# A change to a kernel

A Trainium2 kernel in raw Bass. Each change is traced through the code before it is run; then its result is given, and at the end why.

## The inputs

From the reference program:

~~~python
kernel_name = 'mk_adaln_ffn_d1_seqx_r2_54912a'
_drawn_inputs = setup_inputs
def setup_inputs(seed: int=0):
    np.random.seed(seed)
    _w = jnp.asarray
    def _rec_inputs():
        import jax
        import jax.numpy as jnp
        _rk = jax.random.key(seed)
        x = -7.109e-05 + 0.9999 * jax.random.normal(jax.random.fold_in(_rk, 1), (8, 512, 512), jnp.float32)
        _lenS = 512 - jax.random.randint(jax.random.fold_in(_rk, 7), (8,), 0, max(1, 512 // 4) + 1, jnp.int32)
        _lenS2 = 512 - jax.random.randint(jax.random.fold_in(_rk, 8), (8,), 0, max(1, 512 // 4) + 1, jnp.int32)
        cond_512 = 0.0061147 + 1.02565 * jax.random.normal(jax.random.fold_in(_rk, 11), (8, 256), jnp.float32)
        return (x, cond_512)
    x, cond_512 = _rec_inputs()
    def _L0_cond_setup():
        import jax, jax.numpy as jnp
        import numpy as np
        W_DIM = 256
        CLAMP = 256.0
        key = jax.random.key(seed)
        ks = jax.random.split(key, 6)
        B, L, C = (8, 4096, 512)
        return {'x': jax.random.normal(ks[0], (B, L, C), dtype=jnp.float32), 'w': jax.random.normal(ks[1], (B, W_DIM), dtype=jnp.float32), 'weight': jax.random.normal(ks[2], (C, C), dtype=jnp.float32), 'bias': jax.random.normal(ks[3], (C,), dtype=jnp.float32), 'affine_w': jax.random.normal(ks[4], (C, W_DIM), dtype=jnp.float32), 'affine_b': jnp.ones((C,), dtype=jnp.float32)}
    _L0_cond_all = _L0_cond_setup()
    _L0_cond_in = {k: v for k, v in _L0_cond_all.items() if k in ('weight', 'bias', 'affine_w', 'affine_b')}
    del _L0_cond_all
    def _L0_ffn_setup():
        import jax, jax.numpy as jnp
        import numpy as np
        from math import ceil
        CAPACITY_FACTOR = 2.0
        MIN_CAPACITY = 4
        key = jax.random.key(seed)
        ks = jax.random.split(key, 4)
        B, S, D, Di, E = (4, 1024, 512, 2048, 8)
        x = jax.random.normal(ks[0], (B, S, D), dtype=jnp.float32)
        Wr = jax.random.normal(ks[1], (D, E), dtype=jnp.float32) * D ** (-0.5)
        W1 = jax.random.normal(ks[2], (E, D, Di), dtype=jnp.float32) * D ** (-0.5)
        b1 = jnp.zeros((E, Di), dtype=jnp.float32)
        W2 = jax.random.normal(ks[3], (E, Di, D), dtype=jnp.float32) * Di ** (-0.5)
        b2 = jnp.zeros((E, D), dtype=jnp.float32)
        return {'x': x, 'Wr': Wr, 'W1': W1, 'b1': b1, 'W2': W2, 'b2': b2}
    _L0_ffn_all = _L0_ffn_setup()
    _L0_ffn_in = {k: v for k, v in _L0_ffn_all.items() if k in ('Wr', 'W1', 'b1', 'W2', 'b2')}
    del _L0_ffn_all
    return {'x': x, 'cond_512': cond_512, 'L0_cond_weight': _L0_cond_in['weight'], 'L0_cond_bias': _L0_cond_in['bias'], 'L0_cond_affine_w': _L0_cond_in['affine_w'], 'L0_cond_affine_b': _L0_cond_in['affine_b'], 'L0_ffn_Wr': _L0_ffn_in['Wr'], 'L0_ffn_W1': _L0_ffn_in['W1'], 'L0_ffn_b1': _L0_ffn_in['b1'], 'L0_ffn_W2': _L0_ffn_in['W2'], 'L0_ffn_b2': _L0_ffn_in['b2']}
def setup_inputs(seed=0):
    import zlib
    import numpy as np
    out = dict(_drawn_inputs(seed))
    spreads = {'L0_cond_affine_b': (1.0, 0.2), 'L0_ffn_b1': (0.0, 0.272), 'L0_ffn_b2': (0.0, 0.1)}
    factors = {}
    for name, (base, spread) in spreads.items():
        noise = np.random.default_rng([zlib.crc32(name.encode()), seed]).standard_normal(out[name].shape)
        drawn = base * np.exp(spread * noise) if base else spread * noise
        out[name] = jnp.asarray(drawn.astype(out[name].dtype))
    for name, factor in factors.items():
        out[name] = (out[name] * factor).astype(out[name].dtype)
    return out
~~~

## The kernel

This version passes the check below. Parts that the changes do not touch are left out, as marked.

~~~python
import concourse.bass as bass
from concourse import mybir
from contextlib import ExitStack
def adaln_moe_kernel(nc, xT, x, condT, WT, biasT, affWT, affbT, WrT, W1, b1T, W2, b2, out):
    f32 = mybir.dt.float32
    f32r = mybir.dt.float32r
    bf16 = mybir.dt.bfloat16
    i32 = mybir.dt.int32
    u32 = mybir.dt.uint32
    u16 = mybir.dt.uint16
    ALU = mybir.AluOpType
    ACT = mybir.ActivationFunctionType
    AX = mybir.AxisListType
    NB = 8
    NT = 32
    E = 8
    K = 1024
    NU = 2 * E
    NJ = 16
    NBLK = NU * NJ
    CLAMP = 256.0
    y_d = nc.dram_tensor("y_rows", (NT * 128, 1024), u16, kind="Internal").ap()
    ctx = ExitStack()
    with ctx:
        def sb(name, shape, dt):
            return ctx.enter_context(nc.sbuf_tensor(name, shape, dt))
        def sem(name):
            return ctx.enter_context(nc.semaphore(name))
        R = sb("Rraw", [128, NJ, 1024], f32)
        W1S = sb("W1S", [128, 3, 2, 512], f32r)
        W2S = sb("W2S", [128, 3, 2, 512], f32r)
        XT = sb("XT", [128, 2, 2, 4, 512], f32r)
        HS = sb("HS", [128, 3, 2, 512], f32r)
        HF = sb("HF", [128, 2, 512], f32)
        XR = sb("XR", [128, 4, 1024], u16)
        XU = sb("XU", [128, 4, 8, 128], u16)
        XF = sb("XF", [128, 2, 512], f32)
        YH = sb("YH", [128, 4, 512], f32r)
        YL = sb("YL", [128, 4, 512], f32r)
        OB = sb("OB", [128, 4, 512], f32)
        B2 = sb("B2", [128, 2, 512], f32)
        OH = sb("OH", [128, 2, 8, 128], bf16)
        RH = sb("RH", [128, 5, NT, 8], bf16)
        V = sb("V", [128, 5, NT, 8], bf16)
        HM = sb("HM", [128, NT, 8], bf16)
        S = sb("S", [128, NT, E], f32)
        S2 = sb("S2", [128, 256], f32)
        slo = sb("slo", [128, NT, E], i32)
        shi = sb("shi", [128, NT, E], i32)
        ident = sb("ident", [128, 128], f32)
        io128 = sb("io128", [128, 128], f32)
        BO = sb("BO", [128, 128], bf16)
        TRI = sb("TRI", [128, 128], bf16)
        b1 = sb("b1", [128, E * NJ], f32)
# ... lines 55 to 67 stand in the diff
        dv = sb("dv", [128, 4, NB], f32)
        dsq = sb("dsq", [128, 4, NB], f32)
        dr = sb("dr", [128, 4, NB], f32)
        de = sb("de", [128, 4, NB], f32)
# ... lines 72 to 78 stand in the diff
        rs = sb("rs", [128, 4], f32)
        def slot2(s):
            return R[:, s:s + 2, :].rearrange("p s n -> p (s n)").rearrange("p (c n) -> p c n", c=4)
        XB = [slot2(14), slot2(12)]
        YT = [slot2(10), slot2(8)]
        WTraw = slot2(6)
        WSQ = slot2(4)
        AWT = R[:, 2, :].rearrange("p (k n) -> p k n", k=2)
        sg = R[:, 3, 0:256]
        se = R[:, 3, 256:512]
        mg = R[:, 3, 512:768]
        me = R[:, 3, 768:1024]
        sa = YH[:, 0, 0:256]
        sbq = YH[:, 1, 0:256]
        junk = R[:, 4, 512:768]
        sr = R[:, 5, 0:256]
        sr2 = R[:, 5, 256:512]
        sli = sb("sli", [128, NT * E], i32)
        Jt = sb("Jt", [128, 128], i32)
        Jm = sb("Jm", [128, 128], i32)
        BBt = ctx.enter_context(nc.psum_tensor("BBt", [128, 4, 512], f32))
        Pt = ctx.enter_context(nc.psum_tensor("Pt", [128, 4, 512], f32))
# ... lines 101 to 113 stand in the diff
            return XF[:, n % 2, :].bitcast(u16).rearrange("p (n h) -> p n h", h=2)
        def asf(ap):
            return ap.bitcast(f32)
        s_c = {n: sem(f"s_c_{n}") for n in ("aff", "small", "bias", "b1")}
        s_wt = [sem(f"s_wt{c}") for c in range(4)]
        s_x0 = [sem(f"s_x0{c}") for c in range(4)]
        s_x = [sem(f"s_x{i}") for i in range(2)]
        s_id = sem("s_id")
        s_cst = sem("s_cst")
# ... lines 123 to 135 left out
        s_cl = sem("s_cl")
        s_yh = sem("s_yh")
        s_yl = sem("s_yl")
        s_wr = sem("s_wr")
        s_idr = sem("s_idr")
# ... lines 141 to 151 stand in the diff
        s_hm = sem("s_hm")
        s_yd = [sem(f"s_yd{i}") for i in range(4)]
        s_o0 = sem("s_o0")
        s_s2t = sem("s_s2t")
        s_s2 = sem("s_s2")
        s_cnt = sem("s_cnt")
        s_pc = sem("s_pc")
        s_rr = sem("s_rr")
        s_off = sem("s_off")
# ... lines 161 to 163 left out
        s_v = sem("s_v")
        s_p = sem("s_p")
# ... lines 166 to 170 left out
        s_raw = [sem(f"s_raw{j}") for j in range(NJ)]
# ... lines 172 to 176 left out
        s_B = sem("s_B")
        s_Bt = sem("s_Bt")
        s_g = sem("s_g")
        s_hl = sem("s_hl")
        s_ev = sem("s_ev")
        s_ob = sem("s_ob")
        s_sc = sem("s_sc")
        s_gat = [sem(f"s_gat{i}") for i in range(4)]
        s_xh = sem("s_xh")
        s_xl = sem("s_xl")
# ... lines 187 to 189 left out
        def _(eng):
# ... lines 191 to 198 left out
            eng.dma_start(wr[:, :, :], WrT).then_inc(s_c["small"], 16)
            eng.dma_start(b1[:, :], b1T).then_inc(s_c["b1"], 16)
            def load_w(e, j):
                eng.dma_start(R[:, j, 0:512], W1[e, j]).then_inc(s_raw[j], 16)
                eng.dma_start(R[:, j, 512:1024], W2[e, j]).then_inc(s_raw[j], 16)
            def load_b2(e):
                eng.dma_start(B2[:, e % 2, :], b2[e:e + 1, :].broadcast_to([128, 512])).then_inc(s_b2[e % 2], 16)
            load_w(0, 0)
# ... lines 207 to 234 stand in the diff
                    eng.wait_ge(s_gat[t], 16 * (u + 1))
                    if u:
                        eng.wait_ge(s_it, n + 1)
                        eng.wait_ge(s_il, n + 1)
                    eng.dma_start_transpose(XU[:, t, :, :], XR[:, t, :]).then_inc(s_xt[t], 16)
            transposes(0)
            for j in range(3, 6):
                load_w(0, j)
            for u in range(NU):
                if u + 1 < NU:
                    transposes(u + 1)
                if u % 2 and u + 1 < NU:
                    e = (u + 1) // 2
                    for j in range(NJ):
                        eng.wait_ge(s_w2h, 16 * u + j + 1)
                        eng.wait_ge(s_w2l, 16 * u + j + 1)
                        load_w(e, j)
                        if e >= 2 and j == 4:
                            eng.wait_ge(s_ev, 8 * (e - 1))
                            load_b2(e)
            for i in range(4):
                eng.wait_ge(s_yd[i], 16 * 8)
            eng.wait_ge(s_sc, 64 * NU)
        @block.gpsimd
        def _(eng):
            eng.memset(ident[:, :], 0.0).then_inc(s_p, 1)
            eng.wait_ge(s_p, 1)
            eng.affine_select(out=ident[:, :], in_=ident[:, :], compare_op=ALU.not_equal, fill=1.0,
                              base=0, pattern=[[-1, 128]], channel_multiplier=1).then_inc(s_id, 1)
            eng.memset(gtab[:, :], 0.0).then_inc(s_cst, 1)
            eng.iota(io128[:, :], pattern=[[1, 128]], base=0, channel_multiplier=0,
                     allow_small_or_imprecise_dtypes=True).then_inc(s_cst, 1)
            eng.iota(Jt[:, :], pattern=[[1, 128]], base=128, channel_multiplier=-1).then_inc(s_cst, 1)
            eng.iota(V[:, 0, :, :], pattern=[[0, 256]], base=0, channel_multiplier=1,
# ... lines 269 to 285 stand in the diff
            eng.tensor_tensor(RH[:, :, :, :], V[:, :, :, 0:1].broadcast_to([128, 5, NT, 8]),
                              HM[:, None, :, :].broadcast_to([128, 5, NT, 8]), ALU.mult).then_inc(s_R, 1)
            def gather(u):
                eng.wait_ge(s_idx, u // 2 + 1)
                for t in range(4):
# ... lines 291 to 293 left out
                    eng.indirect_dma_start(
                        XR[:, t, :], None, y_d[:, :],
                        bass.IndirectOffsetOnAxis(idx[:, u // 2, c:c + 1], 0),
                        bounds_check=NT * 128 - 1, oob_is_err=True).then_inc(s_gat[t], 16)
            def scatter(u):
# ... lines 299 to 302 left out
                for t in range(4):
                    c = 4 * (u % 2) + t
                    eng.wait_ge(s_ob, 4 * u + t + 1)
                    eng.indirect_dma_start(
                        out[:, :], bass.IndirectOffsetOnAxis(idx[:, u // 2, c:c + 1], 0),
                        OB[:, t, :], None,
                        bounds_check=NT * 128 - 1, oob_is_err=True,
                        compute_op=ALU.add).then_inc(s_sc, 16)
            for i in range(4):
                eng.wait_ge(s_yd[i], 16 * 8)
# ... lines 313 to 316 left out
            for u in range(NU):
                scatter(u)
                if u + 2 < NU:
                    gather(u + 2)
        @block.scalar
        def _(eng):
            def xm_hi(b):
# ... lines 324 to 326 left out
                for c in range(4):
                    eng.activation(XT[:, b % 2, 0, c, :], XB[b % 2][:, c, :], ACT.Copy,
                                   scale=sty[:, c, b:b + 1]).then_inc(s_xmh, 1)
            def evac(b, o):
                eng.wait_ge(s_cp, 4 * b + o + 1)
                if b >= 2:
                    eng.wait_ge(s_yl, 4 * (b - 1))
                eng.activation(YT[b % 2][:, o, :], BB[o][:, :], ACT.Identity,
# ... lines 335 to 357 stand in the diff
                eng.wait_ge(s_sty, 1)
                eng.wait_ge(s_x0[c], 16)
                eng.activation(XT[:, 0, 0, c, :], XB[0][:, c, :], ACT.Copy,
                               scale=sty[:, c, 0:1]).then_inc(s_xmh, 1)
# ... lines 362 to 397 stand in the diff
                if i >= 3:
                    eng.wait_ge(s_A, i - 2)
                elif i < 3:
                    eng.wait_ge(s_cp, 4 * NB)
                eng.activation(W1S[:, i % 3, 0, :], R[:, j, 0:512], ACT.Copy).then_inc(s_w1h, 1)
            def w2_hi(i):
                j = i % NJ
                eng.wait_ge(s_raw[j], 32 * (i // 32 + 1))
                if i >= 3:
                    eng.wait_ge(s_B, i - 2)
                eng.activation(W2S[:, i % 3, 0, :], R[:, j, 512:1024], ACT.Copy).then_inc(s_w2h, 1)
            def x_upper(u, t):
                n = 4 * u + t
                eng.wait_ge(s_xt[t], 16 * (u + 1))
                if n >= 2:
                    eng.wait_ge(s_xl, n - 1)
                eng.activation(halves(n)[:, :, 1], XU[:, t, 0:4, :].rearrange("p c n -> p (c n)"),
                               ACT.Copy).then_inc(s_it, 1)
            def x_hi(u, t):
# ... lines 417 to 419 left out
                if u >= 2:
                    eng.wait_ge(s_A, NJ * (u - 1))
                eng.activation(XT[:, u % 2, 0, :, 128 * t:128 * t + 128],
                               XF[:, n % 2, :].rearrange("p (c n) -> p c n", c=4), ACT.Copy).then_inc(s_xh, 1)
            eng.wait_ge(s_cst, 5)
# ... lines 425 to 430 left out
            for i in range(NBLK):
# ... lines 432 to 437 left out
                bias = b1[:, (i // 32) * NJ + i % NJ:(i // 32) * NJ + i % NJ + 1]
                if i == 0:
                    eng.wait_ge(s_c["b1"], 16)
                eng.activation(HF[:, i % 2, :], AB[i % 2][:, :], ACT.Gelu, bias=bias)
                eng.activation(HS[:, i % 3, 0, :], AB[i % 2][:, :], ACT.Gelu, bias=bias).then_inc(s_g, 1)
                u, j = i // NJ, i % NJ
                if u + 1 < NU and j in (6, 8, 10, 12):
                    x_upper(u + 1, (j - 6) // 2)
                if u + 1 < NU and j in (7, 9, 11, 13):
                    x_hi(u + 1, (j - 7) // 2)
        @block.vector
        def _(eng):
            chain = [0]
            def link(ins):
                chain[0] += 1
                ins.then_inc(s_v, 1)
                eng.wait_ge(s_v, chain[0])
            eng.wait_ge(s_c["aff"], 48)
            eng.wait_ge(s_sp, 1)
            link(eng.scalar_tensor_tensor(sty[:, :, :], IB[:, 0:32].rearrange("p (c b) -> p c b", c=4), 1.0 / 16.0,
                                          affb[:, :, None].broadcast_to([128, 4, NB]), ALU.mult, ALU.add))
            eng.tensor_tensor(sty2[:, :, :], sty[:, :, :], sty[:, :, :], ALU.mult).then_inc(s_sty, 1)
            def xm_lo_chunk(b, c):
                eng.wait_ge(s_xmh, 4 * b + c + 1)
                eng.scalar_tensor_tensor(XT[:, b % 2, 1, c, :], XB[b % 2][:, c, :], sty[:, c, b:b + 1],
                                         asf(XT[:, b % 2, 0, c, :]), ALU.mult, ALU.subtract).then_inc(s_xml, 1)
            for c in range(4):
                eng.wait_ge(s_wt[c], 16)
                eng.wait_ge(s_wth, c + 1)
                eng.tensor_tensor(wt(1, c), WTraw[:, c, :], asf(wt(0, c)), ALU.subtract).then_inc(s_wtl, 1)
# ... lines 468 to 474 left out
            eng.tensor_scalar(dv[:, :, :], TB[:, 0:32].rearrange("p (c b) -> p c b", c=4), 1e-8, None,
                              ALU.add).then_inc(s_dvv, 1)
            eng.wait_ge(s_dsq, 1)
            link(eng.reciprocal(dr[:, :, :], dsq[:, :, :]))
            link(eng.tensor_tensor(de[:, :, :], dv[:, :, :], dr[:, :, :], ALU.mult))
            link(eng.tensor_tensor(de[:, :, :], de[:, :, :], dr[:, :, :], ALU.mult))
# ... lines 481 to 522 stand in the diff
                link(eng.reciprocal(rs[:, :], sm[:, :]))
                eng.tensor_tensor(S[:, 4 * q:4 * q + 4, :], ex[:, :, :],
# ... lines 525 to 560 stand in the diff
                eng.tensor_scalar(mg[:, q], S2[:, q], thr, None, ALU.is_gt, ALU.add, accum_out=r1[:, h:h + 1])
                last = eng.tensor_scalar(me[:, q], S2[:, q], thr, None, ALU.is_equal, ALU.add,
                                         accum_out=r1[:, 2 + h:3 + h])
            last.then_inc(s_rr, 1)
            eng.wait_ge(s_rr, 1)
            for h in range(2):
                q = slice(128 * h, 128 * h + 128)
                eng.tensor_tensor_scan(sg[:, q], mg[:, q], mg[:, q], 0.0, ALU.add, ALU.max)
                last = eng.tensor_tensor_scan(se[:, q], me[:, q], me[:, q], 0.0, ALU.add, ALU.max)
            link(last)
# ... lines 571 to 581 stand in the diff
            def build_rhs(e):
                if e:
                    eng.wait_ge(s_im, 4 * e)
                eng.tensor_tensor(HM[:, :, :], shi[:, :, e:e + 1].broadcast_to([128, NT, 8]),
                                  io128[:, None, 0:8].broadcast_to([128, NT, 8]), ALU.is_equal).then_inc(s_hm, 1)
# ... lines 587 to 589 left out
                eng.tensor_tensor(RH[:, :, :, :], V[:, :, :, e:e + 1].broadcast_to([128, 5, NT, 8]),
                                  HM[:, None, :, :].broadcast_to([128, 5, NT, 8]), ALU.mult).then_inc(s_R, 1)
            def build_oh(e, q):
# ... lines 593 to 595 left out
                eng.tensor_tensor(OH[:, n % 2, :, :],
                                  slo[:, 8 * q:8 * q + 8, e:e + 1].broadcast_to([128, 8, 128]),
                                  io128[:, None, :].broadcast_to([128, 8, 128]), ALU.is_equal).then_inc(s_oh, 1)
            def finish_idx(e):
                eng.wait_ge(s_im, 4 * e + 4)
                v = IB[:, 0:40].rearrange("p (v h) -> p h v", v=5)
                with nc.allow_low_precision(reason="token numbers below 4096 are exact"):
                    eng.tensor_reduce(idx[:, e, :], v[:, :, 0:2], AX.X, ALU.add).then_inc(s_idx, 1)
                eng.tensor_reduce(G[:, e, :], v[:, :, 2:5], AX.X, ALU.add).then_inc(s_imc, 1)
# ... lines 605 to 608 left out
            def w1_lo(i):
                eng.wait_ge(s_w1h, i + 1)
                eng.tensor_tensor(W1S[:, i % 3, 1, :], R[:, i % NJ, 0:512], asf(W1S[:, i % 3, 0, :]),
                                  ALU.subtract).then_inc(s_w1l, 1)
            def w2_lo(i):
                eng.wait_ge(s_w2h, i + 1)
                eng.tensor_tensor(W2S[:, i % 3, 1, :], R[:, i % NJ, 512:1024], asf(W2S[:, i % 3, 0, :]),
                                  ALU.subtract).then_inc(s_w2l, 1)
            def x_lower(u, t):
                n = 4 * u + t
                eng.wait_ge(s_xt[t], 16 * (u + 1))
                if n >= 2:
                    eng.wait_ge(s_xh, n - 1)
                    eng.wait_ge(s_xl, n - 1)
                eng.tensor_copy(halves(n)[:, :, 0], XU[:, t, 4:8, :].rearrange("p c n -> p (c n)")).then_inc(s_il, 1)
            def x_lo(u, t):
                n = 4 * u + t
                eng.wait_ge(s_xh, n + 1)
                q = slice(128 * t, 128 * t + 128)
                eng.tensor_tensor(XT[:, u % 2, 1, :, q], XF[:, n % 2, :].rearrange("p (c n) -> p c n", c=4),
                                  asf(XT[:, u % 2, 0, :, q]), ALU.subtract).then_inc(s_xl, 1)
            def evac_add(u):
                e = u // 2
                eng.wait_ge(s_b2[e % 2], 16 * (e // 2 + 1))
# ... lines 633 to 647 stand in the diff
                x_lower(0, t)
                x_lo(0, t)
            for i in range(NBLK + 2):
                if i + 2 < NBLK:
                    w1_lo(i + 2)
                if i < NBLK:
                    w2_lo(i)
                    eng.wait_ge(s_g, i + 1)
                    eng.tensor_tensor(HS[:, i % 3, 1, :], HF[:, i % 2, :], asf(HS[:, i % 3, 0, :]),
                                      ALU.subtract).then_inc(s_hl, 1)
                u, j = i // NJ, i % NJ
# ... lines 659 to 667 stand in the diff
                    x_lo(u + 1, (j - 7) // 2)
                if u % 2 == 0 and u + 2 < NU:
                    e = u // 2 + 1
                    if j == 3:
                        build_rhs(e)
# ... lines 673 to 677 left out
        def _(eng):
            mm = nc.tensor.matmul
            eng.wait_ge(s_c["aff"], 48)
            for c in range(4):
                for k in range(2):
                    last = mm(IB[:, 8 * c:8 * c + 8], AWT[:, k, 128 * c:128 * c + 128], cT[:, k, :],
                              start=(k == 0), stop=(k == 1))
            last.then_inc(s_sp, 1)
            def demod():
                eng.wait_ge(s_sty, 1)
                eng.wait_ge(s_wsq, 1)
                for o in range(4):
                    for c in range(4):
                        last = mm(TB[:, 8 * o:8 * o + 8], WSQ[:, c, 128 * o:128 * o + 128], sty2[:, c, :],
                                  start=(c == 0), stop=(c == 3))
                last.then_inc(s_dp, 1)
            def cond(b, o, cs):
                if b and cs[0] == 0:
                    eng.wait_ge(s_ce, 4 * (b - 1) + o + 1)
                for c in cs:
# ... lines 698 to 700 left out
                    for n, (a, d) in enumerate(((0, 0), (0, 1), (1, 0))):
                        last = mm(BB[o][:, :], wt(a, c)[:, 128 * o:128 * o + 128], XT[:, b % 2, d, c, :],
                                  start=(c == 0 and n == 0), stop=(c == 3 and n == 2))
                if cs[-1] == 3:
                    last.then_inc(s_cp, 1)
            def cond0():
                for c in range(4):
# ... lines 708 to 710 left out
                    for o in range(4):
                        for n, (a, d) in enumerate(((0, 0), (0, 1), (1, 0))):
                            last = mm(BB[o][:, :], wt(a, c)[:, 128 * o:128 * o + 128], XT[:, 0, d, c, :],
                                      start=(c == 0 and n == 0), stop=(c == 3 and n == 2))
                        if c == 3:
# ... lines 716 to 771 stand in the diff
                if q == 0:
# ... lines 773 to 781 stand in the diff
                    last = mm(IB[:, 0:40].rearrange("p (v h) -> p v h", v=5), OH[:, (4 * e + q) % 2, k, :],
                              RH[:, :, t, :], start=(t == 0), stop=(t == NT - 1))
                last.then_inc(s_im, 1)
            def A(i):
                u = i // NJ
                if i % NJ == 0:
                    eng.wait_ge(s_xh, 4 * u + 4)
                    eng.wait_ge(s_xl, 4 * u + 4)
                if i >= 2:
                    eng.wait_ge(s_g, i - 1)
                eng.wait_ge(s_w1h, i + 1)
                eng.wait_ge(s_w1l, i + 1)
                for c in range(4):
                    for n, (a, d) in enumerate(((0, 0), (0, 1), (1, 0))):
# ... lines 796 to 812 stand in the diff
                eng.wait_ge(s_w2h, i + 1)
                eng.wait_ge(s_w2l, i + 1)
                eng.wait_ge(s_g, i + 1)
                eng.wait_ge(s_hl, i + 1)
                for t in range(4):
                    if j == 0 and u:
                        eng.wait_ge(s_ev, 4 * (u - 1) + t + 1)
# ... lines 820 to 837 stand in the diff
                u, j = i // NJ, i % NJ
                if u % 2 == 0 and u + 2 < NU and j in (5, 7, 9, 11):
                    lists(u // 2 + 1, (j - 5) // 2)
                if i >= 2:
                    B(i - 2)
# ... lines 843 to 875 left out
~~~

## The check

Each version is built for the chip and then run in the instruction-level simulator with its race detector on. The run must end, and the outputs must be finite and agree with the reference within bounds. A version can fail by a data race, a semaphore race, a deadlock, NaN or inf, wrong values, a read of memory that it has not written, or a refusal by the build. The simulator fills memory that was never written with NaN and refuses most reads of bytes that still belong to an earlier tile. The race detector takes semaphore waits and drains, with what follows from them, as order. Queue order serves between TensorE's matmuls and transposes, except in the row-tile case below; on another engine it does not order a compute instruction's write after an earlier compute instruction's read, whatever the distance. It also counts as data races, when nothing orders them, two engines on one PSUM bank and 32-partition quadrant, reads included; two matmuls from different row tiles of one tiling mode into one bank and quadrant; and two Pool instructions in which different Q7 cores both read or both write the same 16 partitions, the cores being counted from each operand's start partition. A wait on an engine's compute instruction covers its earlier compute instructions. Most reads of SBUF or PSUM bytes last written under another tensor's name are refused, padding included.

## Change 1, to the kernel above

~~~diff
--- before.py
+++ after.py
@@ -55,13 +55,20 @@
         idx = sb("idx", [128, E, 8], u32)
         G = sb("G", [128, E, 8], f32)
         cand = sb("cand", [128, 1], i32)
-        mbit = sb("mbit", [128, 1], i32)
+        clo = sb("clo", [128, 1], i32)
+        chi = sb("chi", [128, 1], i32)
         cnt = sb("cnt", [128, 1], bf16)
         r1 = sb("r1", [128, 4], bf16)
         affb = sb("affb", [128, 4], f32)
         biasc = sb("biasc", [128, 4], f32)
         wr = sb("wr", [128, 4, E], f32)
-        IW = sb("IW", [128, 4, 128 + 2 * E], f32r)
+        IR = sb("IR", [128, 128], f32r)
+        RW = sb("RW", [128, 4, 2 * E], f32r)
+        L1 = sb("L1", [2 * E, 512], f32)
+        PS = sb("PS", [2 * E, E], f32)
+        BOS = sb("BOS", [128, 128], bf16)
+        KR = sb("KR", [1, 128], bf16)
+        KC = sb("KC", [1, 2], bf16)
         cT = sb("cT", [128, 2, NB], f32)
         sty = sb("sty", [128, 4, NB], f32)
         sty2 = sb("sty2", [128, 4, NB], f32)
@@ -72,7 +79,6 @@
         dco = sb("dco", [128, 4, NB], f32)
         gtab = sb("gtab", [128, 2], f32)
         mx = sb("mx", [128, 4], f32)
-        l0 = sb("l0", [128, 4, E], f32)
         lg = sb("lg", [128, 4, E], f32)
         ex = sb("ex", [128, 4, E], f32)
         sm = sb("sm", [128, 4], f32)
@@ -101,13 +107,12 @@
         BB = [BBt[:, i, :] for i in range(4)]
         TB, IB = Pt[:, 0, :], Pt[:, 1, :]
         AB = [Pt[:, 2, :], Pt[:, 3, :]]
-        def rpair(t):
-            if t < NT - 3:
-                return Pt[:, 2 * (t % 2):2 * (t % 2) + 2, :]
-            return (BBt[:, 0:2, :], BBt[:, 2:4, :], Pt[:, 0:2, :])[t - (NT - 3)]
-        def rwords(t):
-            v = rpair(t)[:, :, 0:288].rearrange("p a (c n) -> p a c n", c=2)[:, :, :, 0:128]
-            return v.bitcast(u16).rearrange("p a c (n h) -> p a c n h", h=2)
+        YP = [R[:, 4:6, :].rearrange("p s n -> p (s n)").bitcast(u16).rearrange("p (t k n) -> p t k n", t=4, k=8),
+              XU[:, :, :, :]]
+        def planes(b, h, c):
+            return YP[b % 2][:, :, 4 * h + c, :]
+        def words(b, c):
+            return YT[b % 2][:, c, :].bitcast(u16).rearrange("p (t n h) -> p t n h", t=4, h=2)
         def wt(hl, c):
             return W1S[:, c, hl, :] if c < 3 else W2S[:, 0, hl, :]
         def halves(n):
@@ -141,11 +146,12 @@
         s_lg = sem("s_lg")
         s_ex = sem("s_ex")
         s_S = sem("s_S")
-        s_yt = sem("s_yt")
-        s_yra = sem("s_yra")
-        s_yrv = sem("s_yrv")
-        s_yrw = sem("s_yrw")
-        s_lr = sem("s_lr")
+        s_pu = sem("s_pu")
+        s_pl = sem("s_pl")
+        s_rt = [sem(f"s_rt{i}") for i in range(4)]
+        s_rp = sem("s_rp")
+        s_l1 = sem("s_l1")
+        s_lt = sem("s_lt")
         s_xt = [sem(f"s_xt{i}") for i in range(4)]
         s_it = sem("s_it")
         s_il = sem("s_il")
@@ -207,28 +213,34 @@
             load_w(0, 1)
             load_b2(0)
             load_b2(1)
-            def store_rows(b):
-                for t in range(4 * b, 4 * b + 4):
-                    eng.wait_ge(s_yra, t + 1)
-                    if t < NT - 4:
-                        eng.wait_ge(s_yrv, t + 1)
-                    else:
-                        eng.wait_ge(s_yrw, t - (NT - 4) + 1)
-                    eng.dma_start(y_d[128 * t:128 * t + 128, :], XR[:, t % 4, :]).then_inc(s_yd[t % 4], 16)
+            def y_rows(b):
+                eng.wait_ge(s_pu, 4 * (b + 1))
+                eng.wait_ge(s_pl, 4 * (b + 1))
+                for t in range(4):
+                    if b:
+                        eng.wait_ge(s_yd[t], 16 * b)
+                    eng.dma_start_transpose(XR[:, t, :].rearrange("p (k n) -> p k n", k=8),
+                                            YP[b % 2][:, t, :, :].rearrange("p k n -> p (k n)")).then_inc(s_rt[t], 16)
+            def y_store(b):
+                for t in range(4):
+                    n = 4 * b + t
+                    eng.wait_ge(s_rt[t], 16 * (b + 1))
+                    eng.dma_start(y_d[128 * n:128 * n + 128, :], XR[:, t, :]).then_inc(s_yd[t], 16)
             for b in range(2, NB):
                 eng.wait_ge(s_xmh, 4 * (b - 1))
                 eng.wait_ge(s_xml, 4 * (b - 1))
                 eng.dma_start(XB[b % 2], xT[b]).then_inc(s_x[b % 2], 16)
-                if b >= 3:
-                    store_rows(b - 3)
-            for b in range(NB - 3, NB - 1):
-                store_rows(b)
+                y_rows(b - 2)
+                y_store(b - 2)
+            y_rows(NB - 2)
+            y_store(NB - 2)
             eng.wait_ge(s_yh, 4 * NB)
             eng.wait_ge(s_yl, 4 * NB)
-            for j in [2] + list(range(6, NJ)):
+            y_rows(NB - 1)
+            load_w(0, 2)
+            y_store(NB - 1)
+            for j in range(6, NJ):
                 load_w(0, j)
-                if j == 8:
-                    store_rows(NB - 1)
             def transposes(u):
                 for t in range(4):
                     n = 4 * (u - 1) + t
@@ -269,17 +281,29 @@
                      allow_small_or_imprecise_dtypes=True).then_inc(s_cst, 1)
             eng.iota(V[:, 1, :, :], pattern=[[128, NT], [0, 8]], base=0, channel_multiplier=0,
                      allow_small_or_imprecise_dtypes=True).then_inc(s_cst, 1)
+            eng.memset(PS[:, :], 0.0).then_inc(s_p, 1)
+            eng.wait_ge(s_p, 2)
+            eng.affine_select(out=PS[:, :], in_=PS[:, :], compare_op=ALU.not_equal, fill=1.0,
+                              base=0, pattern=[[-1, E]], channel_multiplier=1).then_inc(s_p, 1)
+            eng.wait_ge(s_p, 3)
+            eng.affine_select(out=PS[:, :], in_=PS[:, :], compare_op=ALU.not_equal, fill=1.0,
+                              base=-E, pattern=[[-1, E]], channel_multiplier=1).then_inc(s_cst, 1)
+            eng.memset(KR[:, :], 2.0 ** 64).then_inc(s_cst, 1)
+            eng.memset(KC[:, 0:1], -float(K)).then_inc(s_cst, 1)
+            eng.memset(KC[:, 1:2], 0.5).then_inc(s_cst, 1)
             Sf = S[:, :, :].rearrange("p t e -> p (t e)")
             Vf = [V[:, i, :, :].rearrange("p t e -> p (t e)") for i in range(5)]
             eng.wait_ge(s_S, NB)
+            for t in range(4):
+                eng.wait_ge(s_rt[t], 16 * (NB - 1))
             eng.tensor_copy(Vf[2], Sf).then_inc(s_p, 1)
-            eng.wait_ge(s_p, 2)
+            eng.wait_ge(s_p, 4)
             eng.tensor_tensor(sr, Sf, Vf[2], ALU.subtract).then_inc(s_p, 1)
-            eng.wait_ge(s_p, 3)
+            eng.wait_ge(s_p, 5)
             eng.tensor_copy(Vf[3], sr).then_inc(s_p, 1)
-            eng.wait_ge(s_p, 4)
+            eng.wait_ge(s_p, 6)
             eng.tensor_tensor(sr2, sr, Vf[3], ALU.subtract).then_inc(s_p, 1)
-            eng.wait_ge(s_p, 5)
+            eng.wait_ge(s_p, 7)
             eng.tensor_copy(Vf[4], sr2).then_inc(s_V, 1)
             eng.wait_ge(s_hm, 1)
             eng.wait_ge(s_V, 1)
@@ -335,23 +359,23 @@
                                scale=dco[:, o, b:b + 1], bias=biasc[:, o:o + 1]).then_inc(s_ce, 1)
             def y_hi(b, c):
                 if b and c == 0:
-                    eng.wait_ge(s_yt, 4 * b)
+                    eng.wait_ge(s_rp, b)
                 eng.wait_ge(s_cl, 4 * b + c + 1)
                 eng.activation(YH[:, c, :], YT[b % 2][:, c, :], ACT.Copy).then_inc(s_yh, 1)
+            def upper(b, c):
+                if b >= 2 and c == 0:
+                    for t in range(4):
+                        eng.wait_ge(s_rt[t], 16 * (b - 1))
+                eng.wait_ge(s_cl, 4 * b + c + 1)
+                eng.activation(planes(b, 0, c), words(b, c)[:, :, :, 1], ACT.Copy).then_inc(s_pu, 1)
+            def l1(b):
+                eng.wait_ge(s_rp, b + 1)
+                if b:
+                    eng.wait_ge(s_lt, b)
+                eng.activation(L1[:, :], (TB, IB)[b % 2][0:2 * E, :], ACT.Copy).then_inc(s_l1, 1)
             def exps(b):
                 eng.wait_ge(s_lg, b + 1)
                 eng.activation(ex[:, :, :], lg[:, :, :], ACT.Exp).then_inc(s_ex, 1)
-            def row_part(t, h):
-                return XR[:, t % 4, 512 * h:512 * h + 512].rearrange("p (a c n) -> p a c n", a=2, c=2)
-            def row_upper(t):
-                eng.wait_ge(s_yt, t + 1)
-                if t >= 4:
-                    eng.wait_ge(s_yd[t % 4], 16 * (t // 4))
-                if t >= NT - 4:
-                    eng.wait_ge(s_lr, t + 1)
-                eng.activation(row_part(t, 0), rwords(t)[:, :, :, :, 1], ACT.Copy).then_inc(s_yra, 1)
-            def row_lower(t):
-                eng.activation(row_part(t, 1), rwords(t)[:, :, :, :, 0], ACT.Copy).then_inc(s_yrw, 1)
             for c in range(4):
                 eng.wait_ge(s_wt[c], 16)
                 eng.activation(wt(0, c), WTraw[:, c, :], ACT.Copy).then_inc(s_wth, 1)
@@ -362,36 +386,36 @@
             eng.activation(WSQ, WTraw, ACT.Square).then_inc(s_wsq, 1)
             xm_hi(1)
             eng.wait_ge(s_c["small"], 16)
-            eng.activation(IW[:, :, 128:144:2], wr[:, :, :], ACT.Copy).then_inc(s_wr, 1)
+            eng.activation(RW[:, :, 0:E], wr[:, :, :], ACT.Copy).then_inc(s_wr, 1)
             eng.wait_ge(s_id, 1)
-            eng.activation(IW[:, :, 0:128], ident[:, None, :].broadcast_to([128, 4, 128]), ACT.Copy).then_inc(s_idr, 1)
+            eng.activation(IR[:, :], ident[:, :], ACT.Copy).then_inc(s_idr, 1)
             eng.wait_ge(s_dvv, 1)
             eng.activation(dsq[:, :, :], dv[:, :, :], ACT.Sqrt).then_inc(s_dsq, 1)
             eng.wait_ge(s_dco, 1)
             eng.wait_ge(s_c["bias"], 16)
             for b in range(NB):
                 evac(b, 0)
+                if b:
+                    upper(b - 1, 2)
+                    upper(b - 1, 3)
                 evac(b, 1)
                 if b:
-                    row_upper(4 * b - 4)
-                    row_upper(4 * b - 3)
+                    l1(b - 1)
                 evac(b, 2)
-                if b:
-                    row_upper(4 * b - 2)
-                    row_upper(4 * b - 1)
                 for c in range(3):
                     y_hi(b, c)
+                if b:
+                    exps(b - 1)
                 evac(b, 3)
                 y_hi(b, 3)
-                if b:
-                    exps(b - 1)
+                upper(b, 0)
+                upper(b, 1)
                 if b + 2 < NB:
                     xm_hi(b + 2)
-            for t in range(NT - 4, NT):
-                row_upper(t)
-                row_lower(t)
-                if t == NT - 4:
-                    exps(NB - 1)
+            l1(NB - 1)
+            upper(NB - 1, 2)
+            upper(NB - 1, 3)
+            exps(NB - 1)
             def w1_hi(i):
                 j = i % NJ
                 eng.wait_ge(s_raw[j], 32 * (i // 32 + 1))
@@ -481,42 +505,35 @@
             link(eng.tensor_scalar(de[:, :, :], de[:, :, :], -0.5, 1.5, ALU.mult, ALU.add))
             eng.tensor_tensor(dco[:, :, :], dr[:, :, :], de[:, :, :], ALU.mult).then_inc(s_dco, 1)
             xm_lo(1)
-            eng.wait_ge(s_cst, 5)
+            eng.wait_ge(s_cst, 9)
             link(eng.tensor_scalar(Jm[:, :], Jt[:, :], 7, None, ALU.bitwise_and))
             link(eng.tensor_scalar(BO[:, :], Jm[:, :], 0.0, None, ALU.is_equal))
             link(eng.scalar_tensor_tensor(TRI[:, :], Jt[:, :], 128.0, BO[:, :], ALU.is_gt, ALU.mult))
+            link(eng.tensor_scalar(BOS[:, :], BO[:, :], 2.0 ** 64, None, ALU.mult))
             eng.wait_ge(s_wr, 1)
-            eng.tensor_tensor(IW[:, :, 129:144:2], wr[:, :, :], asf(IW[:, :, 128:144:2]),
+            eng.tensor_tensor(RW[:, :, E:2 * E], wr[:, :, :], asf(RW[:, :, 0:E]),
                               ALU.subtract).then_inc(s_wr, 1)
             def clip(b, o):
                 eng.wait_ge(s_ce, 4 * b + o + 1)
                 yv = YT[b % 2][:, o, :]
                 eng.tensor_scalar(yv, yv, -CLAMP, CLAMP, ALU.max, ALU.min).then_inc(s_cl, 1)
             def y_lo(b, c):
-                if b and c == 0:
-                    eng.wait_ge(s_yt, 4 * b)
                 eng.wait_ge(s_yh, 4 * b + c + 1)
                 eng.tensor_tensor(YL[:, c, :], YT[b % 2][:, c, :], asf(YH[:, c, :]),
                                   ALU.subtract).then_inc(s_yl, 1)
-            def logits(t):
-                v = rpair(t)[:, :, 0:288].rearrange("p a (c n) -> p a c n", c=2)[:, :, :, 128:144]
-                eng.tensor_reduce(l0[:, t % 4, :], v.rearrange("p a c (e k) -> p e a c k", k=2),
-                                  AX.XYZ, ALU.add).then_inc(s_lr, 1)
-            def row(t):
-                eng.wait_ge(s_yt, t + 1)
-                if t < NT - 4:
-                    eng.wait_ge(s_yra, t + 1)
-                    if t >= 4:
-                        eng.wait_ge(s_yd[t % 4], 16 * (t // 4))
-                    eng.tensor_copy(XR[:, t % 4, 512:1024].rearrange("p (a c n) -> p a c n", a=2, c=2),
-                                    rwords(t)[:, :, :, :, 0]).then_inc(s_yrv, 1)
-                logits(t)
+            def lower(b, c):
+                if b >= 2 and c == 0:
+                    for t in range(4):
+                        eng.wait_ge(s_rt[t], 16 * (b - 1))
+                eng.wait_ge(s_cl, 4 * b + c + 1)
+                eng.tensor_copy(planes(b, 1, c), words(b, c)[:, :, :, 0]).then_inc(s_pl, 1)
             def softmax(q):
-                eng.wait_ge(s_lr, 4 * q + 4)
-                link(eng.tensor_reduce(mx[:, :], l0[:, :, :], AX.X, ALU.max))
+                eng.wait_ge(s_lt, q + 1)
+                lt = AB[q % 2][:, 0:4 * E].rearrange("p (t e) -> p t e", t=4)
+                link(eng.tensor_reduce(mx[:, :], lt, AX.X, ALU.max))
                 if q:
                     eng.wait_ge(s_ex, q)
-                eng.tensor_tensor(lg[:, :, :], l0[:, :, :], mx[:, :, None].broadcast_to([128, 4, E]),
+                eng.tensor_tensor(lg[:, :, :], lt, mx[:, :, None].broadcast_to([128, 4, E]),
                                   ALU.subtract).then_inc(s_lg, 1)
                 eng.wait_ge(s_ex, q + 1)
                 link(eng.tensor_reduce(sm[:, :], ex[:, :, :], AX.X, ALU.add))
@@ -525,36 +542,38 @@
                                   rs[:, :, None].broadcast_to([128, 4, E]), ALU.mult).then_inc(s_S, 1)
             for b in range(NB):
                 clip(b, 0)
+                if b:
+                    lower(b - 1, 2)
+                    lower(b - 1, 3)
                 clip(b, 1)
-                if b:
-                    row(4 * b - 4)
-                    row(4 * b - 3)
                 clip(b, 2)
-                if b:
-                    row(4 * b - 2)
-                    row(4 * b - 1)
                 for c in range(3):
                     y_lo(b, c)
+                if b:
+                    softmax(b - 1)
                 clip(b, 3)
                 y_lo(b, 3)
-                if b:
-                    softmax(b - 1)
+                lower(b, 0)
+                lower(b, 1)
                 if b + 2 < NB:
                     xm_lo(b + 2)
-            for t in range(NT - 4, NT):
-                row(t)
+            lower(NB - 1, 2)
+            lower(NB - 1, 3)
             softmax(NB - 1)
             eng.memset(cand[:, :], 1 << 29)
+            for t in range(4):
+                eng.wait_ge(s_rt[t], 16 * (NB - 1))
             eng.wait_ge(s_s2t, 1)
-            link(eng.tensor_copy(S2[:, :], AB[0][:, 0:256]))
+            link(eng.tensor_copy(S2[:, :], TB[:, 0:256]))
             for n, bit in enumerate(range(29, -1, -1)):
                 eng.tensor_scalar(junk, S2[:, :], cand[:, :].bitcast(f32), None, ALU.is_ge, ALU.add,
                                   accum_out=cnt[:, :]).then_inc(s_cnt, 1)
+                half = (1 << (bit - 1)) if bit else 0
+                eng.tensor_scalar(clo[:, :], cand[:, :], 1 << bit, half, ALU.bitwise_xor, ALU.bitwise_or)
+                link(eng.tensor_scalar(chi[:, :], cand[:, :], half, None, ALU.bitwise_or))
                 eng.wait_ge(s_pc, n + 1)
-                link(eng.tensor_scalar(mbit[:, :], AB[1][:, 0:1], float(K), float(1 << bit), ALU.is_lt, ALU.mult))
-                half = (1 << (bit - 1)) if bit else 0
-                link(eng.scalar_tensor_tensor(cand[:, :], mbit[:, :], half, cand[:, :],
-                                              ALU.bitwise_or, ALU.bitwise_xor))
+                link(eng.tensor_scalar(cand[:, :].bitcast(f32), IB[:, n % 2:n % 2 + 1], clo[:, :].bitcast(f32),
+                                       chi[:, :].bitcast(f32), ALU.max, ALU.min))
             thr = cand[:, :].bitcast(f32)
             for h in range(2):
                 q = slice(128 * h, 128 * h + 128)
@@ -571,11 +590,11 @@
             eng.wait_ge(s_off, 1)
             for h in range(2):
                 q = slice(128 * h, 128 * h + 128)
-                eng.scalar_tensor_tensor(sa[:, q], sg[:, q], AB[1][:, h:h + 1], mg[:, q], ALU.add, ALU.mult)
-                eng.scalar_tensor_tensor(sbq[:, q], se[:, q], AB[1][:, 2 + h:3 + h], me[:, q],
+                eng.scalar_tensor_tensor(sa[:, q], sg[:, q], IB[:, h:h + 1], mg[:, q], ALU.add, ALU.mult)
+                eng.scalar_tensor_tensor(sbq[:, q], se[:, q], IB[:, 2 + h:3 + h], me[:, q],
                                          ALU.add, ALU.mult).then_inc(s_slot, 1)
             eng.wait_ge(s_slt, 1)
-            link(eng.tensor_scalar(sli[:, :], AB[0][:, 0:256], -1.0, None, ALU.add))
+            link(eng.tensor_scalar(sli[:, :], TB[:, 0:256], -1.0, None, ALU.add))
             eng.tensor_scalar(slo[:, :, :].rearrange("p t e -> p (t e)"), sli[:, :], 127, None, ALU.bitwise_and)
             link(eng.tensor_scalar(shi[:, :, :].rearrange("p t e -> p (t e)"), sli[:, :], 7, None,
                                    ALU.arith_shift_right))
@@ -633,15 +652,19 @@
                 if u:
                     eng.wait_ge(s_sc, 64 * u)
                 for t in range(4):
-                    eng.wait_ge(s_Bt, 4 * u + t + 1)
+                    if t < 3:
+                        eng.wait_ge(s_Bt, 3 * u + t + 1)
+                    else:
+                        eng.wait_ge(s_B, NJ * (u + 1))
                     eng.tensor_tensor(OB[:, t, :], BB[t][:, :], B2[:, e % 2, :], ALU.add).then_inc(s_ev, 1)
-            def evac_mul(u):
+                    if u == NU - 1 and t:
+                        evac_mul(u, t - 1)
+            def evac_mul(u, t):
                 e = u // 2
                 eng.wait_ge(s_imc, e + 1)
-                for t in range(4):
-                    c = 4 * (u % 2) + t
-                    eng.wait_ge(s_ev, 4 * u + t + 1)
-                    eng.tensor_scalar(OB[:, t, :], OB[:, t, :], G[:, e, c:c + 1], None, ALU.mult).then_inc(s_ob, 1)
+                c = 4 * (u % 2) + t
+                eng.wait_ge(s_ev, 4 * u + t + 1)
+                eng.tensor_scalar(OB[:, t, :], OB[:, t, :], G[:, e, c:c + 1], None, ALU.mult).then_inc(s_ob, 1)
             w1_lo(0)
             w1_lo(1)
             for t in range(4):
@@ -659,9 +682,10 @@
                 if u >= 1 and j == 1:
                     evac_add(u - 1)
                 if u >= 1 and j == 2 and i < NBLK:
-                    evac_mul(u - 1)
+                    for t in range(4):
+                        evac_mul(u - 1, t)
                 if i == NBLK + 1:
-                    evac_mul(NU - 1)
+                    evac_mul(NU - 1, 3)
                 if u + 1 < NU and j in (6, 8, 10, 12):
                     x_lower(u + 1, (j - 6) // 2)
                 if u + 1 < NU and j in (7, 9, 11, 13):
@@ -716,56 +740,60 @@
                             last.then_inc(s_cp, 1)
                     if c == 2:
                         demod()
-            def rows(t):
-                if t % 4 == 0:
-                    eng.wait_ge(s_yh, t + 4)
-                    eng.wait_ge(s_yl, t + 4)
-                if t == 0:
-                    eng.wait_ge(s_idr, 1)
+            def router(b):
+                if b == 0:
                     eng.wait_ge(s_wr, 2)
                     eng.wait_ge(s_dvv, 1)
-                if 2 <= t < NT - 3:
-                    eng.wait_ge(s_yra, t - 1)
-                    eng.wait_ge(s_lr, t - 1)
-                if t == NT - 1:
-                    eng.wait_ge(s_yrw, 1)
-                    eng.wait_ge(s_lr, t - 2)
-                pair = rpair(t)
+                if b >= 2:
+                    eng.wait_ge(s_l1, b - 1)
                 for c in range(4):
+                    eng.wait_ge(s_yh, 4 * b + c + 1)
+                    eng.wait_ge(s_yl, 4 * b + c + 1)
                     for n, Y in enumerate((YH, YL)):
-                        last = mm(pair[:, c // 2, 144 * (c % 2):144 * (c % 2) + 144],
-                                  Y[:, c, 128 * (t % 4):128 * (t % 4) + 128], IW[:, c, :],
-                                  start=(n == 0), stop=(n == 1))
-                last.then_inc(s_yt, 1)
+                        last = mm((TB, IB)[b % 2][0:2 * E, :], RW[:, c, :], Y[:, c, :],
+                                  start=(c == 0 and n == 0), stop=(c == 3 and n == 1))
+                last.then_inc(s_rp, 1)
+            def router_t(b):
+                if b == 0:
+                    eng.wait_ge(s_cst, 9)
+                if b >= 2:
+                    eng.wait_ge(s_lg, b - 1)
+                eng.wait_ge(s_l1, b + 1)
+                for t in range(4):
+                    last = mm(AB[b % 2][:, E * t:E * t + E], L1[:, 128 * t:128 * t + 128], PS[:, :],
+                              start=True, stop=True)
+                last.then_inc(s_lt, 1)
             cond0()
             for b in range(1, NB):
                 cond(b, 0, (0, 1, 2, 3))
                 cond(b, 1, (0, 1, 2, 3))
-                rows(4 * b - 4)
-                rows(4 * b - 3)
+                router(b - 1)
                 cond(b, 2, (0, 1, 2, 3))
-                rows(4 * b - 2)
-                rows(4 * b - 1)
+                router_t(b - 1)
                 cond(b, 3, (0, 1, 2, 3))
-            for t in range(NT - 4, NT):
-                rows(t)
+            router(NB - 1)
+            router_t(NB - 1)
+            eng.wait_ge(s_id, 1)
             eng.wait_ge(s_S, NB)
             for h in range(2):
-                last = nc.tensor.transpose(AB[0][:, 128 * h:128 * h + 128],
+                last = nc.tensor.transpose(TB[:, 128 * h:128 * h + 128],
                                            S[:, 16 * h:16 * h + 16, :].rearrange("p t e -> p (t e)"), ident[:, :])
             last.then_inc(s_s2t, 1)
             for n in range(30):
+                pc = IB[:, n % 2:n % 2 + 1]
+                for i in range(2):
+                    mm(pc, KR[:, :], KC[:, i:i + 1], start=(i == 0), stop=False)
                 eng.wait_ge(s_cnt, n + 1)
-                mm(AB[1][:, 0:1], BO[:, :], cnt[:, :], start=True, stop=True).then_inc(s_pc, 1)
+                mm(pc, BOS[:, :], cnt[:, :], start=False, stop=True).then_inc(s_pc, 1)
             eng.wait_ge(s_rr, 1)
-            mm(AB[1][:, 0:4], TRI[:, :], r1[:, 0:4], start=True, stop=False)
-            mm(AB[1][:, 1:4:2], BO[:, :], r1[:, 0:4:2], start=False, stop=False)
-            mm(AB[1][:, 2:4], BO[:, :], r1[:, 0:1].broadcast_to([128, 2]), start=False, stop=False)
-            mm(AB[1][:, 2:4], BO[:, :], r1[:, 1:2].broadcast_to([128, 2]), start=False, stop=True).then_inc(s_off, 1)
+            mm(IB[:, 0:4], TRI[:, :], r1[:, 0:4], start=True, stop=False)
+            mm(IB[:, 1:4:2], BO[:, :], r1[:, 0:4:2], start=False, stop=False)
+            mm(IB[:, 2:4], BO[:, :], r1[:, 0:1].broadcast_to([128, 2]), start=False, stop=False)
+            mm(IB[:, 2:4], BO[:, :], r1[:, 1:2].broadcast_to([128, 2]), start=False, stop=True).then_inc(s_off, 1)
             for h in range(2):
                 eng.wait_ge(s_slot, h + 1)
                 for n, v in enumerate((sa, sbq)):
-                    last = mm(AB[0][:, 128 * h:128 * h + 128], v[:, 128 * h:128 * h + 128], IW[:, 0, 0:128],
+                    last = mm(TB[:, 128 * h:128 * h + 128], v[:, 128 * h:128 * h + 128], IR[:, :],
                               start=(n == 0), stop=(n == 1))
             last.then_inc(s_slt, 1)
             def lists(e, q):
@@ -773,9 +801,6 @@
                     eng.wait_ge(s_R, e + 1)
                     if e:
                         eng.wait_ge(s_imc, e)
-                    else:
-                        eng.wait_ge(s_yrw, 4)
-                        eng.wait_ge(s_yra, NT)
                 eng.wait_ge(s_oh, 4 * e + q + 1)
                 for k in range(8):
                     t = 8 * q + k
@@ -796,17 +821,17 @@
                         last = mm(AB[i % 2][:, :], W1S[:, i % 3, a, 128 * c:128 * c + 128], XT[:, u % 2, d, c, :],
                                   start=(c == 0 and n == 0), stop=(c == 3 and n == 2))
                 last.then_inc(s_A, 1)
-            def A_tile(i, t):
-                eng.wait_ge(s_xh, t + 1)
-                eng.wait_ge(s_xl, t + 1)
+            def A_pair(i, t):
+                eng.wait_ge(s_xh, t + 2)
+                eng.wait_ge(s_xl, t + 2)
                 eng.wait_ge(s_w1h, i + 1)
                 eng.wait_ge(s_w1l, i + 1)
-                q = slice(128 * t, 128 * t + 128)
+                q = slice(128 * t, 128 * t + 256)
                 for c in range(4):
                     for n, (a, d) in enumerate(((0, 0), (0, 1), (1, 0))):
                         last = mm(AB[i][:, q], W1S[:, i, a, 128 * c:128 * c + 128], XT[:, 0, d, c, q],
                                   start=(c == 0 and n == 0), stop=(c == 3 and n == 2))
-                if t == 3:
+                if t == 2:
                     last.then_inc(s_A, 1)
             def B(i):
                 u, j = i // NJ, i % NJ
@@ -820,18 +845,14 @@
                     for n, (a, d) in enumerate(((0, 0), (0, 1), (1, 0))):
                         last = mm(BB[t][:, :], HS[:, i % 3, a, 128 * t:128 * t + 128], W2S[:, i % 3, d, :],
                                   start=(j == 0 and n == 0), stop=(j == NJ - 1 and n == 2))
-                    if j == NJ - 1:
+                    if j == NJ - 1 and t < 3:
                         last.then_inc(s_Bt, 1)
-                if j == NJ - 1:
-                    eng.wait_ge(s_Bt, 4 * u + 4)
-                    eng.sem_inc(s_B, 1)
-                else:
-                    last.then_inc(s_B, 1)
+                last.then_inc(s_B, 1)
             for q in range(4):
                 lists(0, q)
-            for t in range(4):
-                A_tile(0, t)
-                A_tile(1, t)
+            for t in (0, 2):
+                A_pair(0, t)
+                A_pair(1, t)
             for i in range(2, NBLK + 2):
                 if i < NBLK:
                     A(i)
~~~

### Trace

**Step 1. Hunks in order.**
- Buffers: `mbit` becomes `clo`/`chi`. `IW` and `l0` go. `IR`, `RW`, `L1`, `PS`, `BOS`, `KR`, `KC` arrive.
- Views: `rpair`/`rwords` become `YP` (`R[:,4:6]` and `XU`), `planes`, `words`.
- Semaphores: `s_yt`, `s_yra`, `s_yrv`, `s_yrw`, `s_lr` are replaced by `s_pu`, `s_pl`, `s_rt`, `s_rp`, `s_l1`, `s_lt`.
- Sync: rows come from a DMA transpose `YP` to `XR`, then the store.
- Pool: builds `PS`, `KR`, `KC`; `s_cst` goes to 9, the `s_p` counts shift, and `s_rt` waits are added.
- Scalar: `upper`, `l1`, `RW`, `IR`.
- Vector: `lower`, a new `softmax` source in `AB`, a new threshold search on `IB`, and `evac_mul` per tile.
- TensorE: `router`, `router_t`, search matmuls into `IB`, transposes into `TB`, `A_pair`, and `s_Bt` for t<3.

**Step 2. Space.** The large tensors from `R` to `B2` take 188,416 B per partition. `OH`, `RH`, `V`, `HM`, `S`, `S2`, `slo`, `shi`, `ident`, `io128`, `BO`, `TRI`, `b1` bring 204,288. `idx` and `G` give 204,800; the small operands through `wr` about 204,982. `IR` 512, `RW` 256, `L1` 2048, `PS` 32, `BOS` 256, `KR` 256, `KC` 4 give 208,346. `cT`, the `sty` and `d*` tensors and the softmax scratch reach about 209,618; `sli`, `Jt`, `Jm` reach 211,666. The Trainium skill's SBUF page leaves about 208 KiB = 212,992 B. The remaining about 1,200 B exceeds a few hundred bytes of rounding on tiny tensors, so it fits.

**Step 3. Constants.** `s_p`: ident memset 1, PS memset 2, first PS select 3, then 4 to 7 around the score splitting; each wait matches. `s_cst`: the old five, then PS, KR and two KC memsets make 9. `PS[p,e]` is 1 at p=e and p=e+8, which adds the high and low router rows.

**Step 4. Row layout.** `R[:,4:6]` holds 2048 f32 = 4096 u16 = 4·8·128. Plane 4h+c is `[channel, token]`; the transposed `XR` row has k=4h+c with the upper halves in k 0..3, which `x_upper` expects (`XU[:, t, 0:4]`). The layout agrees.

**Step 5. Are the planes reused safely?** `YP[0]` lies on `WSQ`. Its reader `demod` finishes before `s_dvv`, and Scalar waits on that before `upper(0,0)`. At b=2, `upper`/`lower` wait `s_rt` ≥ 16, the b=0 transposes. At b=7 they wait 96, the b=5 ones. `junk`, `sr` and `sr2` wait 112, the b=6 transposes and the last user of `YP[0]`. `XR`: `y_rows(b)` waits `s_yd[t]` ≥ 16b. Each `s_rt[t]` has one transfer in flight, since `y_store(b)` waits before the next.

**Step 6. Can `evac(b+2)` overwrite YT before `lower(b,c)` has read it?** Its printed `s_yl` wait stops at `y_lo(b,3)`, while `lower(b,2)` comes later. Scalar has, however, waited for `clip(b+1,1)` in `y_hi(b+1,1)`, and that clip follows `lower(b,3)`. The clip itself waited on `s_ce` of `evac(b+1,1)`, after `upper(b,3)`. Both reads are ordered by `eng.wait_ge(s_cl, 4 * b + c + 1)`.

**Step 7. Does the pipeline stop anywhere?** In trip b=1: PE runs cond 0 and 1, `router(0)` (needs `s_yh`, `s_yl` ≥ 4, from trip 0), cond 2, then `router_t(0)`, which needs `s_l1` ≥ 1. Scalar reaches `l1(0)` after `evac(1,1)`. Vector's `softmax(0)` gets `s_lt` 1 and then `s_ex` 1 after `y_hi(1,2)`. Sync needs `s_pu` and `s_pl` ≥ 4 for `y_rows(0)`, supplied early in trip 1. A middle trip repeats this. The tail order `l1(7)`, uppers, `exps(7)` matches `router(7)`, `router_t(7)`, `softmax(7)`. No cycle appears.

**Step 8. Router banks.** `router(b)` writes `TB`/`IB` alternately and waits `s_l1` ≥ b-1, so the Scalar read of that bank is over. `router_t(b)` writes `AB[b%2]` and waits `s_lg` ≥ b-1, after `softmax(b-2)` has read it. These alternations change banks, 0/1 and 2/3.

**Step 9. Search arithmetic.** `pc` is 2^64·(−1024 + 0.5 + count). With count ≥ 1024 it is at least 2^63 and `min chi` keeps the bit. Otherwise it is at most −2^63 and `max clo` drops it. `clo` ≤ `chi`, both positive patterns, and pointers share f32. The first dropped choice would still be 1<<28, a normal float. Per-partition counts up to 256 are exact in bf16. Values are right if the accesses are ordered.

**Step 10. Does the alternation `n % 2` keep PE away from Vector's read?** PE runs for trip n:
`pc = IB[:, n % 2:n % 2 + 1]`, two `mm(pc, KR[:, :], KC[:, i:i + 1], ...)`, then `eng.wait_ge(s_cnt, n + 1)`, then the `BOS` matmul with `s_pc`.
Vector runs: count with `s_cnt`, `clo`, `chi`, `eng.wait_ge(s_pc, n + 1)`, then `tensor_scalar(cand..., IB[:, n % 2:n % 2 + 1], ...)`.

Trip 0: the `BOS` matmul raises `s_pc` to 1, and Vector may read `IB[:, 0:1]`. PE at once issues trip 1's `KR` matmuls to `IB[:, 1:2]`, with no wait before them; the next wait, `s_cnt` ≥ 2, stands after them. Vector's read follows only `s_pc` ≥ 1. Neither access waits for the other.

`IB` is `Pt[:, 1, :]`, so columns 0 and 1 are 4 bytes apart in one 2 KiB bank. `KR` is `[1,128]`, so its output covers all 128 partitions, every quadrant, and Vector reads all 128 too. Disjoint columns do not help: the skill's PSUM page says a different address in the same bank and quadrant still collides. The same pair recurs for n = 1 to 28; only n = 29 has no successor `KR` pair, since `s_rr` guards the next matmul.

**Step 11. Could an earlier wait cover it?** Trip 1's `KR` matmuls have behind them only `s_cnt` ≥ 1, raised by the count before trip 0's read. For trip n+1 it is `s_cnt` ≥ n+1, again before Vector's read n. The pair stays unordered.

**Step 12. Remaining places.** The dropped `s_idr` wait is covered by later Scalar increments that PE awaits, such as `s_l1`. `load_w(0, 6..15)` follows `s_pu`, `s_pl` ≥ 32. `A_pair` waits t+2 and raises `s_A` at t=2, once per block. `evac_add` takes `s_Bt` 3u+t+1 for t<3 and `s_B` 16(u+1) for t=3, matching `B`. The last unit multiplies tiles 0..2 inside `evac_add(15)` and tile 3 after it, so `s_ob` reaches 64 in order.

**Step 13. Weighing.** Layout, counts, space and waits hold in the other hunks. The search lets PE write bank 1 ahead of time while Vector reads the same bank and quadrants, on every trip but the last. The forecast is a data race by PSUM bank conflict, met at trip 1's `KR` matmuls against trip 0's `cand` update.

Verdict before the run: it fails with a data race (chance of passing: 4 in 100).

### Result

The version failed with a data race.

~~~text
PsumBankConflict: PSUM bank conflict (core 0): DVE READ(Pt) and the earlier PE WRITE(Pt) both use PSUM bank 5, partitions 0-31, and nothing orders them: the earlier instruction is PE instruction #511 and engine DVE is only synchronized with PE instructions through #509.
Prior Instruction I-8656 :  PE Matmult out=[dt.float32@Pt_set+513:[[2048, 128], [1, 1]]] in=[dt.bfloat16@KC_set+1:[[2, 1], [1, 1]], dt.bfloat16@KR_set:[[128, 1], [1, 128]]] start_tensor_calc=False stop_tensor_calc=False tile_size=(32, 128) tile_position=(0, 0) 
Current Instruction I-5347 : DVE TensorScalarPtr wait:S[s_pc]>=1 out=[dt.float32@cand_set:[[1, 128], [1, 1]]] in=[dt.float32@Pt_set+512:[[2048, 128], [1, 1]], dt.float32@clo_set:[[1, 128], [1, 1]], dt.float32@chi_set:[[1, 128], [1, 1]]] op0=AluOpType.max reverse0=False op1=AluOpType.min reverse1=False apply_transpose=False is_tensor_scalar_addr=False is_scalar_tensor_tensor=False is_tensor_tensor_scan=False negate_second_output=False  update:S[s_v]++1
~~~

## Trying a fix

Step 10 found this fault. Bank 5 is `IB`; PE #511, writing at `Pt_set+513`, is trip 1's second `KR` matmul, while DVE reads `Pt_set+512` for trip 0's `cand`, having synchronized only through #509, trip 0's `BOS` matmul. Alternate trips need different banks.

~~~diff
--- before.py
+++ after.py
@@ -573,5 +573,5 @@
                 link(eng.tensor_scalar(chi[:, :], cand[:, :], half, None, ALU.bitwise_or))
                 eng.wait_ge(s_pc, n + 1)
-                link(eng.tensor_scalar(cand[:, :].bitcast(f32), IB[:, n % 2:n % 2 + 1], clo[:, :].bitcast(f32),
+                link(eng.tensor_scalar(cand[:, :].bitcast(f32), (IB, TB)[n % 2][:, 0:1], clo[:, :].bitcast(f32),
                                        chi[:, :].bitcast(f32), ALU.max, ALU.min))
             thr = cand[:, :].bitcast(f32)
@@ -781,5 +781,5 @@
             last.then_inc(s_s2t, 1)
             for n in range(30):
-                pc = IB[:, n % 2:n % 2 + 1]
+                pc = (IB, TB)[n % 2][:, 0:1]
                 for i in range(2):
                     mm(pc, KR[:, :], KC[:, i:i + 1], start=(i == 0), stop=False)
~~~

Trip n+1 now writes the other bank while Vector reads trip n's. Trip n+2 returns behind `s_cnt` ≥ n+2, raised after that read. Trip 1 enters `TB` behind `s_cnt` ≥ 1, which follows the `S2` copy; `s_rr` and `s_slot` guard later writes. No buffer or count changes. The remaining risk is a second fault hidden until now in the row transposes or the later hunks, whose printed waits look complete. Chance of passing: 86 in 100.

The patched version passed the check.

The run confirms that banks 5 and 4, `IB` and `TB`, can take alternate trips; the patched version was not run on a chip. The patch cures the fault, keeps the prefill and gives up nothing of the change. "Alternate trips need different banks" is too strong: moving both `KR` matmuls below `eng.wait_ge(s_cnt, n + 1)` would also order the pair, but it loses the prefill. No other place shows the slip.

## Why change 1 failed

What decides is that PSUM accesses of two engines that nothing orders conflict by bank and 32-partition quadrant, whatever the address, which is in the check's rules and in the Trainium skill's PSUM page. The earlier loop also used one bank, but its only matmul stood behind `s_cnt`, and each count followed the linked `cand` update.

On a chip. That page measures `PSUM_COLLISION` and wrong read data when such accesses overlap, so the search could read wrong data or end with that error (not run).

The trace in hindsight. The forecast was right. Step 10 decided it, with step 11 showing that `s_cnt` ≥ 1 comes too early to order the pair; both hold. The trace's "bank 1" is counted inside `Pt`, the message's bank 5 across PSUM. The recount of step 2 gives 188,416 B for the large tensors and 204,288 B through `b1` again. Step 5 leaned on the unprinted wait between `demod` and `s_dvv`. The patched version passes with only the bank choice changed, so the doubts about space, layout, plane reuse and search arithmetic are settled for the simulator.

To carry over. When a change lets TensorE prefill the next PSUM result ahead of its wait while Vector reads the previous one, check that the two alternating places lie in different banks, or at least in different 32-partition quadrants of one bank, since different columns of one bank and quadrant still collide.
